# A change to a kernel

A Trainium2 kernel in raw Bass. Each change is traced through the code before it is run; then its result is given, and at the end why.

## The inputs

The reference program's inputs, by name, type and shape:

~~~text
x: float32 [16, 128, 128]
ctx_1024: float32 [16, 77, 128]
L0_attn_Wq: float32 [128, 128]
L0_attn_bq: float32 [128]
L0_attn_Wk: float32 [128, 128]
L0_attn_bk: float32 [128]
L0_attn_Wv: float32 [128, 128]
L0_attn_bv: float32 [128]
L0_attn_Wo: float32 [128, 128]
L0_attn_bo: float32 [128]
L0_attn_rel_table: float32 [129, 8]
L0_xattn_Wq: float32 [128, 1024]
L0_xattn_Wk: float32 [128, 1024]
L0_xattn_Wv: float32 [128, 1024]
L0_xattn_Wo: float32 [1024, 128]
L0_ffn_router_w: float32 [8, 128]
L0_ffn_router_b: float32 [8]
L0_ffn_experts_inter: float32 [7, 128, 512]
L0_ffn_experts_out: float32 [7, 512, 128]
L1_attn_q_w: float32 [128, 128]
L1_attn_k_w: float32 [128, 128]
L1_attn_v_w: float32 [128, 128]
L1_attn_Wq: float32 [16, 16, 8]
L1_attn_Wk: float32 [16, 16, 8]
L1_attn_g_w: float32 [256, 128]
L1_attn_g_b: float32 [256]
L1_attn_base_decay_logits: float32 [16, 16]
L1_attn_out_w: float32 [128, 128]
L1_attn_out_b: float32 [128]
L1_attn_ln_g: float32 [128]
L1_attn_ln_b: float32 [128]
L1_xattn_in_proj_weight: float32 [384, 128]
L1_xattn_in_proj_bias: float32 [384]
L1_xattn_out_proj_weight: float32 [128, 128]
L1_xattn_out_proj_bias: float32 [128]
L1_ffn_w1: float32 [512, 128]
L1_ffn_conv_w: float32 [512, 1, 3]
L1_ffn_conv_b: float32 [512]
L1_ffn_w2: float32 [128, 512]
~~~

## The kernel

This version passes the check below. Parts that the changes do not touch are left out, as marked.

~~~python
from contextlib import ExitStack
import numpy as np
import concourse.bass as bass
from concourse import mybir
F32 = mybir.dt.float32
BF16 = mybir.dt.bfloat16
U32 = mybir.dt.uint32
ALU = mybir.AluOpType
ACT = mybir.ActivationFunctionType
AX = mybir.AxisListType
P = 128
B = 16
C = 77
H = 16
DH = P // H
XH = 64
XC = H * XH // P
# ... lines 18 to 23 left out
CAP = B * P // (E + 1)
SLOTS = E * CAP
R = 16
# ... lines 27 to 32 stand in the diff
          "a0_bv": P, "a0_bq": 1, "a0_bk": 1, "head8": 4}
PART_K = {"c0_wk": H * XH}
PART_B = {"c0_wv": H * XH, "a0_wo": P, "c0_wq": H * XH, "c0_wo": XC * P, "m_router": E + 1}
PART_L = {"a1_wqs": P, "a1_wk": P, "a1_wks": P, "a1_wv": P, "a1_wg": H * R, "a1_rq": 2 * P, "a1_rk": 2 * P,
# ... lines 37 to 51 left out
WL_AT, WL_N = offsets(PART_L)
WF_AT, WF_N = offsets(PART_F)
C_AT, C_N = offsets(COLUMNS)
# ... lines 55 to 72 stand in the diff
    "pe": ("a_t0:12 a_t2:12 rel:14 b_x:13 v0:13 b_s0:12 b_t1:10 a_out:13 b_t2:9 r_rank:13 b_s1:13 r_rank:8 "
            "b_q:13 a_t1:12 rel_last:15 r_rank:9 b_t0:13 b_t2:11 a_t2:14 b_v0:10 a_t1:11 b_t1:13 a_t2:11 "
            "r_rank:6 b_x:11 b_r:8 a_t1:13 b_v1:10 b_v0:9 v0:12 a_t0:11 b_q:10 v0:11 a_t2:13 keys:13 a_t1:15 "
            "a_t2:15 b_t2:13 rel:13 b_t3:9 a_t3:14 b_t3:13 b_q:12 a_t3:13 a_t3:11 b_v1:9 keys:14 b_t3:10 "
# ... lines 77 to 109 left out
    "act": ("b_e0:12 b_t2:9 b_t2:10 b_e3:14 b_e3:10 b_t0:14 a_e3:12 b_qlo:10 a_t2:15 a_e0:12 a_qkv:15 a_t2:12 "
# ... lines 111 to 116 left out
            "v0:10 v0:15 b_qlo:12 r_a:15 b_ln:8 b_e1:12 b_t2:15 b_x:14 a_v:15 a_e2:15 keys:14 b_t2:13 b_e2:12 "
            "keys:15 a_e1:14 r_a:11 r_a:9 b_e1:10 a_e1:12 b_t2:12 b_ln:12 b_r:9 b_e0:14 a_ln:15 keys:12 a_v:12 "
            "b_t2:11 b_t0:12 b_t0:13 a_e2:12 b_t0:11 a_e2:13 b_e0:11 rel2:15 b_e0:13 b_t0:10 b_e2:11 a_ln:11 "
            "b_r:8").split(),
# ... lines 121 to 127 stand in the diff
            "e_st d_s3:1 e_inj d_v:1 d_out:1 e_v d_x:2").split(),
    "dve": ("f_clamp:-1 d_m2:1 d_m3:1 f_silu:-1 c_s0:2 f_q0:-1 c_s1:2 c_st:2 c_ag:2 f_q1:-1 d_add:1 f_q2:-1 "
            "d_st:1 d_ag:1 c_norm:2 f_q3:-1 f_q4:-1 d_n0:1 d_n1:1 D_st:1 D_ag:1 e_div v1:1 d_norm:1 e_add e_st "
            "e_ag d_r1:2 e_norm d_r0:2 f_i0 d_rope:2 f_i1 f_add:-1 f_i2 f_st:-1 f_i3 f_ag:-1 f_i4 f_norm:-1 "
# ... lines 132 to 137 left out
BEGUN1 = dict.fromkeys(("a_qkv", "rel", "rel0", "rel1", "rel2", "rel3", "rel_last", "rel_fill"), 2)
BEGUN2 = {**dict.fromkeys(("c_s0", "c_s1", "c_st", "c_ag", "c_ln", "c_norm", "d_x", "d_qk", "d_gv", "d_gates", "d_gate",
                           "d_sig", "d_fade", "d_r0", "d_r1", "d_rope", "d_rank"), 1), "gather": 2}
def rounds(order, until=B + 24, tail=()):
# ... lines 142 to 148 left out
                yield name, t
    for entry in tail:
        name, _, t = entry.partition(":")
# ... lines 152 to 158 stand in the diff
        def sem(name):
            return ctx.enter_context(nc.semaphore(name))
        bank = [ctx.enter_context(nc.psum_tensor(f"bank{i}", [P, 512], F32)) for i in range(8)]
# ... lines 162 to 179 left out
        def w(name, a=0, b=None):
            for at, t in ((WA_AT, wa), (WK_AT, wk), (WB_AT, wb), (WL_AT, wl)):
                if name in at:
                    lo, hi = at[name]
                    return t[:, lo + a:(hi if b is None else lo + b)]
# ... lines 185 to 193 left out
        x_all = sb("x_all", [P, B, P])
        xT_ld = [sb(f"xT_ld{i}", [P, P]) for i in range(4)]
        cT = sb("ctxT", [P, B, C])
        rext = sb("rext", [P, H, M])
        rel = sb("rel", [P, 2, H, P])
# ... lines 199 to 202 left out
        rl = sb("rl", [P, H])
        sc = sb("sc", [P, H, P])
        pTa = sb("pTa", [P, H, P])
        pTb = sb("pTb", [P, H, P])
# ... lines 207 to 213 stand in the diff
        nmT = sb("nmT", [P, P])
        rba = sb("rba", [P, P])
# ... lines 216 to 260 left out
        t1, t2, qk, eg = (flat0[:, at + i * 2 * P:at + (i + 1) * 2 * P].rearrange("p (c t) -> p c t", c=2)
                          for i in range(4))
# ... lines 263 to 269 stand in the diff
        xd = oTb[:, 2, :]
        y2, xb, xb2, xe = (oTb[:, i, :] for i in (3, 4, 5, 6))
# ... lines 272 to 292 left out
        ld_c, ld_x, ld_keys, ld_xT = sem("ld_c"), sem("ld_x"), sem("ld_keys"), [sem(f"ld_xT{i}") for i in range(4)]
        ld_wa, ld_wb, ld_wl, ld_wf = (sem(f"ld_w{k}") for k in "ablf")
        ld_experts, ld_conv = sem("ld_experts"), sem("ld_conv")
        ld_rel, st_out = ([sem(f"{n}{i}") for i in range(2)] for n in ("ld_rel", "st_out"))
        st_rel, st_zero = sem("st_rel"), sem("st_zero")
        st_xg, st_yg, ld_g = sem("st_xg"), [sem(f"st_yg{i}") for i in range(2)], [sem(f"ld_g{i}") for i in range(3)]
        ld_xg = [sem(f"ld_xg{i}") for i in range(4)]
        pre_pool, pre_act, pre_ones = sem("pre_pool"), sem("pre_act"), sem("pre_ones")
        dve_step, act_step = sem("dve_step"), sem("act_step")
        k0_ps, k0_sb = sem("k0_ps"), sem("k0_sb")
        a_qkv, a_q, a_kv = sem("a_qkv"), sem("a_q"), sem("a_kv")
        r_s, r_mid, r_last, r_lastc, r_left, r_right = (sem(n) for n in (
            "r_s", "r_mid", "r_last", "r_lastc", "r_left", "r_right"))
        scores, maxed, exped = ({k: sem(f"{k}_{n}") for k in "ab"} for n in ("scores", "maxed", "exped"))
        a_turned, a_pT_act, a_pT_dve = sem("a_turned"), sem("a_pT_act"), sem("a_pT_dve")
        b_even, b_pT_act, b_pT_dve = sem("b_even"), sem("b_pT_act"), sem("b_pT_dve")
        values = {k: sem(f"{k}_values") for k in "abde"}
        recips = {k: sem(f"{k}_recips") for k in "abe"}
        oT_ready = {k: sem(f"{k}_oT_ready") for k in "abde"}
        proj = {k: sem(f"{k}_proj") for k in "abdef"}
        var, inv = ({k: sem(f"{k}_{n}") for k in "abcdDef"} for n in ("var", "inv"))
        normed = {k: sem(f"{k}_normed") for k in "abcDef"}
        xT_ps, xT_ready = ({k: sem(f"{k}_{n}") for k in "abcD"} for n in ("xT_ps", "xT_ready"))
# ... lines 316 to 321 stand in the diff
        m_xT, m_xT_act, m_xT_dve, m_up, m_hid_act, m_hid_dve, m_down, m_y_act, m_y_dve = (sem(n) for n in (
# ... lines 323 to 333 stand in the diff
        def run(order, table, begun, until=B + 24, tail=()):
            for name, t in rounds(order, until, tail):
                if t < begun.get(name, 0):
                    continue
                table[name](t)
        block = ctx.enter_context(nc.Block())
        @block.sync
        def _(sp):
            sp.dma_start(wa[:], w_a).then_inc(ld_wa, 16)
            sp.dma_start(xT_ld[0][:], xT_in[0]).then_inc(ld_xT[0], 16)
            sp.dma_start(cT[:], cT_in).then_inc(ld_keys, 16)
            sp.dma_start(xT_ld[1][:], xT_in[1]).then_inc(ld_xT[1], 16)
            sp.dma_start(row_sb[:], rows.partition_broadcast(P)).then_inc(ld_c, 16)
            sp.dma_start(xT_ld[2][:], xT_in[2]).then_inc(ld_xT[2], 16)
            sp.dma_start(xT_ld[3][:], xT_in[3]).then_inc(ld_xT[3], 16)
            def store_rel(t):
                sp.wait_ge(r_left, t + 1)
                sp.wait_ge(r_right, t + 1)
                sp.dma_start(rel_dram[t].rearrange("(i c) -> i c", c=RROW),
                             rext[:, :, :].rearrange("p h m -> p (h m)")).then_inc(st_rel, 16)
            def load_rel(t):
                if t + 2 < B and t >= 2:
                    sp.wait_ge(a_qkv, t - 1)
                    sp.dma_start(xT_ld[(t + 2) % 4][:], xT_in[t + 2]).then_inc(ld_xT[(t + 2) % 4], 16)
                if t == 2:
                    sp.dma_start(wl[:], w_l).then_inc(ld_wl, 16)
                need(sp, maxed["a"], 4 * (t - 1))
                sp.wait_ge(st_rel, 16 * (t + 1))
                skewed = rel_dram[t, P - 1:P - 1 + P * (RROW - 1)].rearrange("(i c) -> i c", c=RROW - 1)
# ... lines 363 to 369 stand in the diff
            sp.dma_start(w2e, w_down).then_inc(ld_experts, 16)
            sp.wait_ge(values["b"], 2 * B)
            sp.dma_start(fw, w_f).then_inc(ld_wf, 16)
            sp.dma_start(wconv, conv[0:3].partition_broadcast(P)).then_inc(ld_conv, 16)
            sp.dma_start(cbias, conv[3:4].partition_broadcast(32)).then_inc(ld_conv, 16)
            sp.wait_ge(st_xg, 16 * 2 * B)
# ... lines 376 to 379 left out
            for k, lo, hi in ((0, 0, 4), (0, 4, 7), (1, 7, 11), (1, 11, 13), (1, 13, 14)):
                sp.wait_ge(m_y_act, (hi + 1) // 2)
                sp.wait_ge(m_y_dve, hi // 2)
                sp.dma_start(yg_dram[(lo + 1) * P:(hi + 1) * P].rearrange("(n p) d -> p n d", p=P), yg[:, lo:hi, :]
                             ).then_inc(st_yg[k], 16)
            def f_store(t):
                sp.wait_ge(normed["f"], t + 1)
                sp.dma_start(out[t], out_sb[t % 2][:]).then_inc(st_out[t % 2], 16)
            run(ORDER2["sp"], {"f_store": f_store}, BEGUN2)
            for i in range(2):
                sp.wait_ge(st_out[i], 16 * B // 2)
        @block.gpsimd
        def _(pool):
# ... lines 393 to 431 left out
            def send(t):
# ... lines 433 to 435 left out
                for k in range(2):
                    G.indirect_dma_start(
                        out=xg_dram, out_offset=bass.IndirectOffsetOnAxis(
                            ap=to_slot[:, 2 * t + k:2 * t + k + 1], axis=0),
                        in_=x_all[:, t, :], in_offset=None).then_inc(st_xg, 16)
# ... lines 441 to 453 left out
            def d_res(t):
# ... lines 455 to 457 left out
                pool.wait_ge(normed["c"], t + 1)
                need(pool, normed["D"], t)
                G.tensor_tensor(xb, x_all[:, t, :], row("a1_bo"), ALU.add).then_inc(xb_ready["d"], 1)
                G.tensor_tensor(xb2, x_all[:, t, :], row("a1_lnb"), ALU.add).then_inc(xb_ready["d"], 1)
            def e_res(t):
                pool.wait_ge(normed["D"], t + 1)
# ... lines 464 to 470 stand in the diff
            G.tensor_tensor(wconv, wconv, fw[:, 0:HID].unsqueeze(1).broadcast_to([P, 3, HID]), ALU.mult
                            ).then_inc(w_ready, 1)
# ... lines 473 to 478 left out
        def _(pe):
            def mm(out_, lhsT, rhs, start=True, stop=True):
                return pe.matmul(out_, lhsT, rhs, start=start, stop=stop)
# ... lines 482 to 485 left out
            def a_qkv_(t):
# ... lines 487 to 490 left out
                mm(bank[2][:, 2 * P:3 * P], xT_ld[t % 4][:], w("a0_wv")).then_inc(a_qkv, 1)
            def rel_last(t):
                pe.wait_ge(a_q, t + 1)
                pe.wait_ge(a_kv, t + 1)
                mm(bank[2][:, 3 * P:3 * P + H], q[t % 3][:], w("a0_rel_last")).then_inc(r_last, 1)
            def rel_scores(t):
                pe.wait_ge(a_kv, t + 1)
                pe.wait_ge(r_lastc, t + 1)
                need(pe, maxed["a"], 4 * (t - 1))
                need(pe, oT_ready["a"], t - 2)
# ... lines 501 to 508 stand in the diff
                    need(pe, k0_sb, n - 3)
                    mm(bank[4 + n % 4][:, 0:(hi - lo) * C], w("c0_wk", c * P, (c + 1) * P),
                       flat[:, lo * C:hi * C]).then_inc(k0_ps, 1)
# ... lines 512 to 517 stand in the diff
                need(pe, a_pT_dve, 2 * t)
                need(pe, r_mid, 4 * min(t + 2, B))
                for i in range(4):
                    mm(bank[i][:], q[t % 3][strip(i), :], kbd[t % 3][strip(i), :, :]).then_inc(scores["a"], 1)
# ... lines 522 to 543 left out
            def a_values(t):
                if t + 1 < B:
                    pe.wait_ge(maxed["a"], 4 * (t + 1) + 1)
# ... lines 547 to 549 left out
                head_sums(bank[0], pTa, P).then_inc(values["a"], 1)
            def a_out(t):
                if t == 0:
                    pe.wait_ge(ld_wb, 16)
                if t + 1 < B:
                    pe.wait_ge(maxed["a"], 4 * (t + 1) + 2)
                pe.wait_ge(oT_ready["a"], t + 1)
# ... lines 557 to 565 stand in the diff
                need(pe, b_pT_act, 2 * t)
                need(pe, b_pT_dve, 2 * t)
                if t == 0:
                    pe.wait_ge(k0_sb, 3 * XC)
                for c in range(XC):
                    last = mm(bank[4 + c // 4][:, (c % 4) * P:(c % 4 + 1) * P], w("c0_wq", c * P, (c + 1) * P), xTb[:])
                    if c % 4 == 3:
                        last.then_inc(b_q, 1)
            def b_scores(j):
                def f(t):
                    pe.wait_ge(b_qhi if j else b_qlo, t + 1)
# ... lines 577 to 579 left out
                    for c in range(4 * j, 4 * j + 4):
                        for i in range(2):
                            last = mm(bank[(4 if j else 6) + i][:, (c % 4) * C:(c % 4 + 1) * C], q0[half(i), c, :],
                                      k0[half(i), t, c, :])
                            if c % 4 == 3:
                                last.then_inc(scores["b"], 1)
                return f
            def b_turn(i):
# ... lines 588 to 600 stand in the diff
                            pe.wait_ge(r_slots, 2 * sum(1 for b in BATCHES if b[1] <= t - 2) - 1)
                    for a in range(4):
                        last = pe.transpose(bank[(6, 7, 4, 5)[i]][0:C, a * P:(a + 1) * P], pB[:, 4 * i + a, :], ident)
                    last.then_inc(turned, 1)
                return f
# ... lines 606 to 612 left out
            def at_key(h):
                return 8 * (h // 8) + 4 * (h % 2) + h % 8 // 2
            def b_values(j):
# ... lines 616 to 621 stand in the diff
                        pe.wait_ge(maxed["b"], 4 * (t + 1) + 1 + 2 * j)
                    for u in range(2):
                        for v in range(2):
# ... lines 625 to 631 stand in the diff
                for c in range(XC):
                    if c % 4 == 0:
                        pe.wait_ge(oT_ready["b"], 2 * t + 1 + c // 4)
# ... lines 635 to 648 stand in the diff
                pe.wait_ge(normed["b"], t + 1)
                if t + 2 < B:
                    pe.wait_ge(maxed["b"], 4 * (t + 3))
# ... lines 652 to 655 left out
                pe.transpose(bank[5][:, 0:P], x_all[:, t, :], ident).then_inc(xT_ps["b"], 1)
            def b_lg(t):
# ... lines 658 to 661 left out
            def rank(t):
# ... lines 663 to 668 left out
                pe.wait_ge(r_pick, sum(1 for b in BATCHES if b[1] <= hi))
                if t + 4 < B:
                    pe.wait_ge(maxed["b"], 4 * (t + 4))
# ... lines 672 to 682 left out
                mm(ps, ones[:], cum[:, before, :].unsqueeze(1).broadcast_to([P, hi - lo, E + 1]), start=False
                   ).then_inc(r_rank, 1)
# ... lines 685 to 697 left out
            run(ORDER1["pe"], {
                "a_qkv": a_qkv_, "rel": rel_scores, "rel_last": rel_last,
# ... lines 700 to 706 stand in the diff
                mm(bank[i][:, 0:(hi - lo) * C], w("c1_wk"), flat[:, lo * C:hi * C]).then_inc(k0_ps, 1)
            idle(3, 15)
            pe.wait_ge(w_sum, 1)
            mm(bank[7][:, 0:2], ones[:], wabs[:]).then_inc(w_mean, 1)
            for n in range(2 * E):
                pe.wait_ge(ld_xg[(n + 2) // 4], 16)
                if n == 0:
                    pe.wait_ge(k0_sb, 3 * XC + 3)
# ... lines 715 to 770 left out
            def d_s3(t):
                if t == 0:
                    idle(6, 1)
                pe.wait_ge(d_masked, 4 * t + 1)
                for c in range(2):
                    last = mm(bank[1][:, c * 2 * P:(c + 1) * 2 * P], kd[strip(3), c, :], qd[strip(3), c, :, :])
                last.then_inc(d_att, 1)
            def d_values(t):
                if t == 0:
                    idle(6, 1)
                pe.wait_ge(d_masked, 4 * t + 4)
# ... lines 782 to 787 left out
                last.then_inc(values["d"], 1)
# ... lines 789 to 791 left out
            def e_x(t):
                pe.wait_ge(normed["D"], t + 1)
                need(pe, oT_ready["e"], t)
                pe.transpose(bank[3][:, 0:P], xD[t % 2], ident).then_inc(xT_ps["D"], 1)
            def e_q_(t):
                if t == B - 1:
                    idle(1, 2)
                pe.wait_ge(xT_ready["D"], t + 1)
                mm(bank[3][:, P:2 * P], w("c1_wq"), xTe).then_inc(b_q, 1)
# ... lines 801 to 807 stand in the diff
            def e_nm(t):
                pe.wait_ge(maxed["b"], 4 * (B + t) + 4)
# ... lines 810 to 818 left out
            def e_values(t):
# ... lines 820 to 823 left out
                head_sums(bank[3], pTe, C).then_inc(values["e"], 1)
# ... lines 825 to 827 left out
            def v1(t):
                pe.wait_ge(exped["b"], 4 * (B + t))
                mm(bank[5][0:C, 0:P], cT[:, t, :], w("c1_wv")).then_inc(v_ps, 1)
            def f_x(t):
                if t >= B - 2:
                    idle(1, 6 if t == B - 1 else 2)
                pe.wait_ge(f_xd, t + 1)
                need(pe, var["f"], t)
                pe.transpose(bank[7][:, 0:P], xd, ident).then_inc(f_xT_ps, 1)
# ... lines 837 to 876 left out
        def _(act):
            A = nc.scalar
# ... lines 879 to 884 left out
            A.dma_start(wb[:], w_b).then_inc(ld_wb, 16)
# ... lines 886 to 891 left out
            def a_q_(t):
                act.wait_ge(a_qkv, t + 1)
                A.activation(q[t % 3][:], bank[2][:, 0:P], ACT.Identity, bias=w("a0_bq")).then_inc(a_q, 1)
            def rel_mid(i):
                def f(t):
# ... lines 897 to 899 left out
                    A.activation(rext[:, 4 * i:4 * i + 4, MAX_REL - 1:MAX_REL - 1 + P],
                                 bank[i][:].rearrange("p (a r) -> p a r", a=4), ACT.Copy).then_inc(r_mid, 1)
                return f
            def key_chunk(n):
# ... lines 904 to 906 left out
                A.activation(k0[:, lo:hi, c, :], bank[4 + n % 4][:, 0:(hi - lo) * C].rearrange(
                    "p (b j) -> p b j", j=C), ACT.Copy, scale=XH ** -0.5).then_inc(k0_sb, 1)
# ... lines 909 to 911 left out
                        key_chunk(n)
            def a_exp(i):
# ... lines 914 to 920 stand in the diff
                def f(t):
                    act.wait_ge(a_turned, 4 * t + i + 1)
                    need(act, values["a"], t)
                    A.activation(pTa[:, 4 * i:4 * i + 4, :], bank[i][:].rearrange("p (a i) -> p a i", a=4), ACT.Copy
                                 ).then_inc(a_pT_act, 1)
                return f
            def head_recips(k, b, dst):
                def f(t):
                    act.wait_ge(values[k], t + 1)
                    step(A.activation(dst, bank[b][:, P:2 * P], ACT.Ln))
                    A.activation(dst, dst, ACT.Exp, scale=-1.0).then_inc(recips[k], 1)
                return f
            def deviation(k):
                def f(t):
                    act.wait_ge(var[k], t + 1)
                    step(A.activation(lnv[k][:], mv[k][:, 1:2], ACT.Ln, bias=eps[:]))
                    A.activation(rstd[k][:], lnv[k][:], ACT.Exp, scale=-0.5).then_inc(inv[k], 1)
                return f
            def copy_T(came, b, dst, ready, lo=0, base=0):
                def f(t):
                    act.wait_ge(came, base + t + 1)
                    A.activation(dst, bank[b][:, lo:lo + P], ACT.Copy).then_inc(ready, 1)
                return f
            def b_qlo_(t):
                act.wait_ge(b_q, 2 * t + 1)
                A.activation(q0[:, 0:4, :], bank[4][:].rearrange("p (c i) -> p c i", c=4), ACT.Copy).then_inc(b_qlo, 1)
            def exp_T(i, b, dst, base=0):
                def f(t):
                    act.wait_ge(turned, 4 * (base + t) + i + 1)
                    A.activation(dst[0:C, 4 * i:4 * i + 4, :], bank[b][0:C, :].rearrange("p (a i) -> p a i", a=4),
                                 ACT.Exp).then_inc(exped["b"], 1)
                return f
            def b_exp(i):
                def f(t):
                    act.wait_ge(maxed["b"], 4 * t + i + 1)
                    part = pB[:, 4 * i:4 * i + 4, :]
                    A.activation(part, part, ACT.Exp).then_inc(exped["b"], 1)
                return f
            def b_turn(i):
                def f(t):
                    act.wait_ge(turned, 4 * t + i + 1)
                    if t == 0:
                        act.wait_ge(st_zero, 32)
                    need(act, values["b"], 2 * (t - 1) + 1 + i // 2)
# ... lines 965 to 974 stand in the diff
                lo, hi = BATCH_AT[t]
                act.wait_ge(r_shift, sum(1 for b in BATCHES if b[1] <= hi))
                A.activation(lg[:, lo:hi, :], lg[:, lo:hi, :], ACT.Exp).then_inc(r_exp, 1)
# ... lines 978 to 992 left out
            run(ORDER1["act"], {
                "keys": last_keys,
                "a_qkv": a_q_, **{f"rel{i}": rel_mid(i) for i in range(4)}, **{f"a_e{i}": a_exp(i) for i in range(4)},
# ... lines 996 to 1002 stand in the diff
            step(A.activation(nloglam[:], loglam[:], ACT.Ln, bias=1.0))
            step(A.activation(loglam[:], nloglam[:], ACT.Copy, scale=-1.0))
# ... lines 1005 to 1018 left out
            def m_y(n):
                act.wait_ge(m_down, n + 1)
                A.activation(yg[:, n, :], bank[3][:, 0:P], ACT.Copy).then_inc(m_y_act, 1)
            def d_gates(t):
                act.wait_ge(d_gv, t + 1)
                need(act, d_qkd, 2 * t)
# ... lines 1025 to 1034 stand in the diff
                act.wait_ge(b_q, 2 * B + t + 1)
# ... lines 1036 to 1044 stand in the diff
                act.wait_ge(f_hT, t + 1)
                A.activation(hqT, bank[7][:], ACT.Copy, bias=-ROUND).then_inc(f_hT_sb, 1)
            c_ln, d_x = deviation("c"), copy_T(xT_ps["c"], 0, xTd, xT_ready["c"])
# ... lines 1048 to 1068 left out
        def _(dve):
            V = nc.vector
            steps = [0]
            def mark(ins):
                steps[0] += 1
                ins.then_inc(dve_step, 1)
                return steps[0]
            def after(count):
                dve.wait_ge(dve_step, count)
# ... lines 1078 to 1095 left out
            def rel_last(t):
                dve.wait_ge(r_last, t + 1)
                need(dve, r_right, t)
                V.tensor_copy(rl[:], bank[2][:, 3 * P:3 * P + H]).then_inc(r_lastc, 1)
            def a_max(j):
# ... lines 1101 to 1115 stand in the diff
                    dve.wait_ge(a_turned, 4 * t + i + 1)
                    need(dve, values["a"], t)
                    V.tensor_copy(pTa[:, 4 * i:4 * i + 4, :], bank[i][:].rearrange("p (a i) -> p a i", a=4)
# ... lines 1119 to 1141 left out
            def norm(k, dst, ready):
                def f(t):
                    dve.wait_ge(inv[k], t + 1)
                    V.tensor_scalar(dst(t), y[k][:], mv[k][:, 0:1], rstd[k][:, 0:1], ALU.subtract, ALU.mult
                                    ).then_inc(ready, 1)
                return f
# ... lines 1148 to 1166 left out
            def b_less(i):
                def f(t):
                    past(f"b_m{i}", t)
                    need(dve, turned, 4 * (t - 1) + i + 1)
                    V.tensor_tensor(pB[:, 4 * i:4 * i + 4, :], bank[(6, 7, 4, 5)[i]][:, 0:4 * C].rearrange(
                        "p (a j) -> p a j", a=4), nmxb[:, 4 * i:4 * i + 4].unsqueeze(2).broadcast_to([P, 4, C]), ALU.add
                        ).then_inc(maxed["b"], 1)
# ... lines 1174 to 1185 left out
            def b_turn(i):
                def f(t):
                    dve.wait_ge(turned, 4 * t + i + 1)
                    if t == 0:
                        dve.wait_ge(st_zero, 32)
                    need(dve, values["b"], 2 * (t - 1) + 1 + i // 2)
                    V.tensor_copy(pTb[0:C, 4 * i:4 * i + 4, :], bank[(6, 7, 4, 5)[i]][0:C, :].rearrange(
                        "p (a i) -> p a i", a=4)).then_inc(b_pT_dve, 1)
                return f
            def b_out(j):
                def f(t):
                    dve.wait_ge(values["b"], 2 * t + j + 1)
# ... lines 1198 to 1206 stand in the diff
            def batch(t):
                lo, hi = BATCH_AT[t]
                return lo, hi, hi - lo, sum(1 for b in BATCHES if b[1] <= hi)
# ... lines 1210 to 1268 left out
            def r_rows(t):
# ... lines 1270 to 1280 left out
                at = mark(V.tensor_tensor(r_slot[:, rows_, :], ranks, each("base"), ALU.add))
# ... lines 1282 to 1319 left out
            V.tensor_tensor(rext[:, :, MAX_REL - 1 + P:M], rl[:].unsqueeze(2).broadcast_to([P, H, MAX_REL]),
                            ones[:, 0:1].unsqueeze(2).broadcast_to([P, H, MAX_REL]), ALU.mult).then_inc(r_right, 1)
# ... lines 1322 to 1327 left out
            run(ORDER1["dve"], {
                "a_qkv": a_kv_, "rel_last": rel_last, "a_m0": a_max(0), "a_m1": a_max(1), "a_t1": a_turn(1),
                "a_t3": a_turn(3), "a_div": divide("a", 0, rba[:], oTa[:]),
                "a_add": add("a", 1, lambda t: x_all[:, t, :]), "a_st": stats_("a"), "a_ag": moments("a"), "a_ln": a_norm,
                "b_qhi": b_qhi_, **{f"b_m{i}": b_max(i) for i in range(4)},
                **{f"b_l{i}": b_less(i) for i in range(4)},
# ... lines 1334 to 1340 stand in the diff
                dve.wait_ge(k0_ps, 3 * XC + i + 1)
                n = (hi - lo) * C
                V.scalar_tensor_tensor(
                    out=k1bd[:, :, lo * C:hi * C], in0=bank[i][:, 0:n].unsqueeze(1).broadcast_to([P, 4, n]),
                    scalar=col("c1_bk"), in1=head8s[:].unsqueeze(2).broadcast_to([P, 4, n]), op0=ALU.add,
                    op1=ALU.mult).then_inc(k0_sb, 1)
            dve.wait_ge(ld_wf, 16)
            step(V.tensor_reduce(wabs[:, 0:1], fw[:, 0:HID], AX.X, ALU.add, apply_absolute_value=True))
            V.tensor_reduce(wabs[:, 1:2], fw[:, HID:2 * HID], AX.X, ALU.add, apply_absolute_value=True).then_inc(w_sum, 1)
# ... lines 1350 to 1418 left out
            def d_keys(t):
                dve.wait_ge(d_rank, t + 1)
                dve.wait_ge(d_faded, t + 1)
                V.tensor_tensor(kd, bank[0][:, 2 * P:4 * P].rearrange("p (c t) -> p c t", c=2), eg, ALU.mult
                                ).then_inc(d_qkd, 1)
            def d_mask(i):
                def f(t):
                    dve.wait_ge(d_att, 4 * t + i + 1)
                    V.tensor_tensor(scd[:, 4 * i:4 * i + 4, :], bank[(1, 2, 0, 1)[i]][:].rearrange(
                        "p (a t) -> p a t", a=4), const("causal").unsqueeze(1).broadcast_to([P, 4, P]), ALU.mult
                        ).then_inc(d_masked, 1)
# ... lines 1430 to 1441 left out
            def d_norm(t):
                dve.wait_ge(inv["D"], t + 1)
                V.tensor_scalar(xD[t % 2], y["d"][:], mv["D"][:, 0:1], rstd["D"][:, 0:1], ALU.subtract, ALU.mult
                                ).then_inc(normed["D"], 1)
            def e_out(t):
# ... lines 1447 to 1453 stand in the diff
                def f(t):
                    if i == 0:
                        if k == "f_i":
                            dve.wait_ge(normed["e"], t + 1)
# ... lines 1458 to 1471 left out
            def f_i3(t):
                past("f_i2", t)
                need(dve, f_xT_ps, t)
                keep("f_i3", t, V.tensor_scalar(xd, xE[t % 2][:], scol[:, 2:3], ROUND, ALU.mult, ALU.add))
            def f_i4(t):
# ... lines 1477 to 1483 stand in the diff
                V.tensor_scalar(ftmp, fs, scol[:, 5:6], ROUND, ALU.mult, ALU.add).then_inc(f_hq, 1)
            def f_q4(t):
# ... lines 1486 to 1492 left out
                                                        in1=xE[t % 2][:], op0=ALU.mult, op1=ALU.add))
            def f_norm(t):
# ... lines 1495 to 1505 stand in the diff
                ternary(i)
            m_turn(1)
# ... lines 1508 to 1564 left out
def kernel(**inputs):
# ... lines 1566 to 1578 left out
    rank = {}
# ... lines 1580 to 1583 left out
        rank[name] = bd.reshape(P, H * R)
# ... lines 1585 to 1628 left out
    nc = bacc.Bacc("TRN2", target_bir_lowering=False, num_devices=1)
    args = [nc.dram_tensor(k, v.shape, F32, kind="ExternalInput").ap() for k, v in arrays.items()]
    out = nc.dram_tensor("out", (B, P, P), F32, kind="ExternalOutput").ap()
# ... lines 1632 to 1637 stand in the diff
~~~

## The check

Each version is built for the chip and then run in the instruction-level simulator with its race detector on. The run must end, and the outputs must be finite and agree with the reference within bounds. A version can fail by a data race, a semaphore race, a deadlock, NaN or inf, wrong values, a read of memory that it has not written, or a refusal by the build. The simulator fills memory that was never written with NaN and refuses most reads of bytes that still belong to an earlier tile. The race detector takes semaphore waits and drains, with what follows from them, as order. Queue order serves between TensorE's matmuls and transposes, except in the row-tile case below; on another engine it does not order a compute instruction's write after an earlier compute instruction's read, whatever the distance. It also counts as data races, when nothing orders them, two engines on one PSUM bank and 32-partition quadrant, reads included; two matmuls from different row tiles of one tiling mode into one bank and quadrant; and two Pool instructions in which different Q7 cores both read or both write the same 16 partitions, the cores being counted from each operand's start partition. A wait on an engine's compute instruction covers its earlier compute instructions. Most reads of SBUF or PSUM bytes last written under another tensor's name are refused, padding included.

## Change 1, to the kernel above

~~~diff
--- before.py
+++ after.py
@@ -27,6 +27,7 @@
 MID = P // 2
 EPS = 1e-5
 EXP_MAX = 1e18
+FAR = 3e38
 ROUND = 1.5 * 2.0 ** 23
 QMAX = 127.0
 PART_A = {"a0_wq": P, "a0_wk": P, "a0_wv": P, "a0_rel": 4 * P, "a0_rel_last": H,
@@ -55,18 +56,21 @@
 R_AT, R_N = offsets(ROWS)
 K_AT, K_N = offsets(CONSTS)
 BATCHES = ((0, 8), (8, 13), (13, 15), (15, 16))
+CHUNKS_EARLY = ((0, 1), (2, 3))
+CHUNK_AT = {0: 4, 2: 5, 4: 6, 6: 7, 8: 8, 10: 9}
+EARLY = 2 * sum(len(part) for part in CHUNKS_EARLY)
 BATCH_AT = {hi - 1: (lo, hi) for lo, hi in BATCHES}
 ORDER1 = {
-    "pe": ("a_t2:1 a_t3:1 b_t1:-1 b_t2:-1 b_t3:-1 a_s:2 keys:2 b_q a_v:1 b_s0 b_s1 a_qkv:4 b_v0:-1 b_v1:-1 "
+    "pe": ("a_t2:1 a_t3:1 b_t1:-1 b_t2:-1 b_t3:-1 a_s:2 keys:2 v_early:2 b_q a_v:1 b_s0 b_s1 a_qkv:4 b_v0:-1 b_v1:-1 "
             "a_out:1 b_out:-1 rel_last:4 b_r:-2 v0 b_lg:-2 rel:4 b_x:1 a_t0:2 a_t1:2 r_rank:-3 b_t0").split(),
-    "dve": ("a_t3 b_t1:-2 b_t3:-2 a_m0:1 b_qhi:-1 a_m1:1 b_m0:-1 b_m1:-1 b_l0:-1 b_m2:-1 b_l1:-1 b_l2:-1 a_div "
+    "dve": ("a_t3 b_t1:-2 b_t3:-2 a_m0:1 b_qhi:-1 a_m1:1 v_early:1 b_m0:-1 b_m1:-1 b_l0:-1 b_m2:-1 b_l1:-1 b_l2:-1 a_div "
             "b_norm:-3 b_u0:-2 b_m3:-1 b_u1:-2 a_qkv:3 b_l3:-1 b_sum0:-1 a_add b_rec0:-1 a_st rel_last:3 "
             "b_add:-2 a_ag b_sum1:-1 a_ln r_p1:-4 r_n:-5 b_lg:-3 r_w:-19 r_a:-3 r_b:-4 b_st:-2 r_s:-3 r_p0:-3 "
             "b_rec1:-1 b_ag:-2 v0:-1 a_t1:1 r_rows:-4 r_c:-4").split(),
-    "act": ("a_e0:4 b_qlo:2 a_e1:4 a_e2:4 a_v:3 a_qkv:6 b_e0:2 keys:4 b_e1:2 a_e3:4 b_e2:2 b_e3:2 b_r a_ln:3 "
+    "act": ("a_e0:4 b_qlo:2 a_e1:4 a_e2:4 keys:4 a_v:3 a_qkv:6 b_e0:2 b_e1:2 a_e3:4 b_e2:2 b_e3:2 b_r a_ln:3 "
             "v0:2 r_a rel0:6 rel1:6 b_x:3 rel2:6 rel3:6 a_t0:4 b_ln:1 b_t0:2 a_t2:4 b_t2:2").split(),
     "pool": "b_n0:1 b_n1:1 r_send:-9 rel_fill:5".split(),
-    "sp": "load_rel:5 store_rel:6".split(),
+    "sp": "load_rel:5 v_early:4 v_late:2 v_load:4 store_rel:6".split(),
 }
 UNTIL1 = 14
 TAIL1 = {
@@ -121,7 +125,7 @@
     "pool": ("rel_fill:14 r_send:5 b_n1:11 r_send:6 r_send:3 b_n0:15 b_n0:13 b_n1:15 r_send:7 r_send:4 r_send:8 "
             "rel_fill:15 b_n0:12 r_send:9 r_send:1 r_send:10 r_send:11 b_n1:13 r_send:12 b_n1:14 r_send:13 "
             "b_n0:14 b_n1:12 r_send:14 b_n0:11 r_send:15 r_send:0 r_send:2").split(),
-    "sp": "load_rel:15 store_rel:14 load_rel:14 store_rel:15".split(),
+    "sp": "load_rel:15 store_rel:14 load_rel:14 store_rel:15 v_load:14 v_load:15".split(),
 }
 ORDER2 = {
     "pe": ("v1 f_turn:-2 e_out:-1 d_qk:1 e_x d_gv:1 f_down:-2 e_q d_rank:1 f_x:-1 e_s f_up:-1 e_nm d_s01:1 "
@@ -152,7 +156,7 @@
         if int(t) >= left.get(name, 0):
             yield name, int(t)
 def decoder(nc, x_in, xT_in, cT_in, w_a, w_k, w_b, w_l, w_f, w_up, w_down, columns, rows, conv, consts, out,
-            rel_dram, xg_dram, yg_dram):
+            rel_dram, xg_dram, yg_dram, v_dram):
     with ExitStack() as ctx:
         def sb(name, shape, dt=F32):
             return ctx.enter_context(nc.sbuf_tensor(name, shape, dt))
@@ -207,7 +211,8 @@
         q0 = sb("q0", [P, XC, P])
         oTb = sb("oTb", [P, XC, P])
         rb = early[:, 0:XC * P].rearrange("p (c i) -> p c i", c=XC)
-        v0 = sb("v0", [P, H, XH])
+        v0 = [sb(f"v0{i}", [P, H, XH]) for i in range(2)]
+        vs = [sb(f"vs{i}", [P, H * XH]) for i in range(2)]
         nmxa = sb("nmxa", [P, H])
         nmxb, sumb, recb = sb("nmxb", [P, H]), sb("sumb", [P, H]), sb("recb", [P, H])
         nmb = sb("nmb", [P, P])
@@ -263,7 +268,7 @@
         qd = kbd[0][:, :, :].rearrange("p (c a) t -> p c a t", c=2)
         kd = kbd[1][:, 0:2, :]
         he = kbd[2][:, :, :].rearrange("p a t -> p (a t)")
-        fw = v0[:, :, :].rearrange("p h d -> p (h d)")
+        fw = v0[0][:, :, :].rearrange("p h d -> p (h d)")
         fs = q0[:, 0:4, :].rearrange("p h i -> p (h i)")
         ftmp = q0[:, 4:8, :].rearrange("p h i -> p (h i)")
         hqT = oTb[:, 0:2, :].rearrange("p h i -> p (h i)").bitcast(BF16)
@@ -316,6 +321,7 @@
         b_q, b_qlo, b_qhi = sem("b_q"), sem("b_qlo"), sem("b_qhi")
         nm_ps, nm_sb, turned = (sem(n) for n in ("nm_ps", "nm_sb", "turned"))
         v_ps, v_lo, v_hi = sem("v_ps"), sem("v_lo"), sem("v_hi")
+        st_v, ld_v = ([sem(f"{n}{i}") for i in range(2)] for n in ("st_v", "ld_v"))
         logits, lg_sb = sem("logits"), sem("lg_sb")
         r_shift, r_exp, r_pick, r_rank, r_slots = (sem(n) for n in ("r_shift", "r_exp", "r_pick", "r_rank", "r_slots"))
         r_cum = sem("r_cum")
@@ -323,11 +329,15 @@
             "m_xT", "m_xT_act", "m_xT_dve", "m_up", "m_hid_act", "m_hid_dve", "m_down", "m_y_act", "m_y_dve"))
         w_sum, w_mean, w_ready = (sem(n) for n in ("w_sum", "w_mean", "w_ready"))
         xb_ready = {k: sem(f"xb_{k}") for k in "de"}
-        d_qk, d_gv, d_gate0, d_gate1, d_gate, d_faded, d_v, d_rope, d_rank, d_qkd, d_att, d_masked = (sem(n) for n in (
-            "d_qk", "d_gv", "d_gate0", "d_gate1", "d_gate", "d_faded", "d_v", "d_rope", "d_rank", "d_qkd", "d_att",
+        d_qk, d_gv, d_gate, d_faded, d_v, d_rope, d_rank, d_qkd, d_att, d_masked = (sem(n) for n in (
+            "d_qk", "d_gv", "d_gate", "d_faded", "d_v", "d_rope", "d_rank", "d_qkd", "d_att",
             "d_masked"))
-        f_xd, f_xT_ps, f_xT, f_h, f_e, f_e1, f_sig, f_hq, f_hT, f_hT_sb = (sem(n) for n in (
-            "f_xd", "f_xT_ps", "f_xT", "f_h", "f_e", "f_e1", "f_sig", "f_hq", "f_hT", "f_hT_sb"))
+        f_xd, f_xT_ps, f_xT, f_h, f_sig, f_hq, f_hT, f_hT_sb = (sem(n) for n in (
+            "f_xd", "f_xT_ps", "f_xT", "f_h", "f_sig", "f_hq", "f_hT", "f_hT_sb"))
+        def chunks_late(t):
+            return sum(1 for r in CHUNK_AT if r <= t)
+        def chunk_rows(n):
+            return min(P, B * C - n * P)
         def need(eng, s, value):
             if value > 0:
                 eng.wait_ge(s, value)
@@ -363,7 +373,28 @@
                 sp.dma_start(rel[:, t % 2, 0:H - 1, :], skewed[:, 0:(H - 1) * M].rearrange(
                     "i (h m) -> i h m", m=M)[:, :, 0:P]).then_inc(ld_rel[t % 2], 16)
                 sp.dma_start(rel[:, t % 2, H - 1, :], skewed[:, (H - 1) * M:(H - 1) * M + P]).then_inc(ld_rel[t % 2], 16)
-            run(ORDER1["sp"], {"store_rel": store_rel, "load_rel": load_rel}, BEGUN1, UNTIL1, TAIL1["sp"])
+            def store_chunk(n):
+                k = chunk_rows(n)
+                sp.dma_start(v_dram[n * P:n * P + k], vs[n % 2][0:k, :]).then_inc(st_v[n % 2], 16)
+            def store_early(t):
+                if t < len(CHUNKS_EARLY):
+                    for n in CHUNKS_EARLY[t]:
+                        sp.wait_ge(v_hi, 2 * n + 2)
+                        store_chunk(n)
+            def store_late(t):
+                if t in CHUNK_AT:
+                    sp.wait_ge(v_lo, chunks_late(t))
+                    sp.wait_ge(v_hi, EARLY + chunks_late(t))
+                    store_chunk(CHUNK_AT[t])
+            def load_v(t):
+                last = ((t + 1) * C - 1) // P
+                for i in range(2):
+                    need(sp, st_v[i], 16 * ((last + 2 - i) // 2))
+                need(sp, values["b"], 2 * (t - 1))
+                sp.dma_start(v0[t % 2][0:C, :, :].rearrange("p h d -> p (h d)"), v_dram[t * C:(t + 1) * C]
+                             ).then_inc(ld_v[t % 2], 16)
+            run(ORDER1["sp"], {"store_rel": store_rel, "load_rel": load_rel, "v_early": store_early, "v_late": store_late,
+                               "v_load": load_v}, BEGUN1, UNTIL1, TAIL1["sp"])
             sp.wait_ge(st_rel, 16 * B)
             sp.dma_start(w1e, w_up).then_inc(ld_experts, 16)
             sp.wait_ge(maxed["a"], 4 * B)
@@ -464,7 +495,7 @@
                 need(pool, var["e"], t)
                 G.tensor_tensor(xe, xD[t % 2], row("c1_bo"), ALU.add).then_inc(xb_ready["e"], 1)
             def d_fade(t):
-                pool.wait_ge(d_gate, t + 1)
+                pool.wait_ge(d_gate, 3 * t + 3)
                 G.tensor_tensor(eg, eg, dk, ALU.mult).then_inc(d_faded, 1)
             pool.wait_ge(ld_conv, 32)
             pool.wait_ge(w_ready, 2)
@@ -501,8 +532,11 @@
                 need(pe, var["a"], t - 2)
                 for i in range(4):
                     mm(bank[i][:], q[t % 3][strip(i), :], w("a0_rel")[strip(i), :]).then_inc(r_s, 1)
+            cTf = cT[:, :, :].rearrange("p b j -> p (b j)")
             def keys(first, end):
                 pe.wait_ge(ld_keys, 32)
+                if first == 21:
+                    pe.wait_ge(v_hi, 4)
                 flat = cT[:, :, :].rearrange("p b j -> p (b j)")
                 for n in range(first, end):
                     c, (lo, hi) = n // 3, ((0, 6), (6, 11), (11, 16))[n % 3]
@@ -512,6 +546,23 @@
             def last_keys(t):
                 if t < 2:
                     keys(18 + 3 * t, 21 + 3 * t)
+            def early_values(t):
+                if t >= len(CHUNKS_EARLY):
+                    return
+                if t == 0:
+                    pe.wait_ge(ld_wb, 16)
+                for n in CHUNKS_EARLY[t]:
+                    for i in range(2):
+                        h = 2 * n + i
+                        if t == 0 and h < 3:
+                            pe.wait_ge(k0_sb, 18 + h)
+                        elif t == 0:
+                            pe.wait_ge(k0_sb, 21)
+                        else:
+                            pe.wait_ge(k0_sb, 3 * XC)
+                            pe.wait_ge(v_hi, 4)
+                        mm(bank[4 + (h + 1) % 4][0:P, :], cTf[:, n * P:(n + 1) * P], w("c0_wv", i * 512, (i + 1) * 512)
+                           ).then_inc(v_ps, 1)
             def a_scores(t):
                 pe.wait_ge(a_kv, t + 1)
                 need(pe, a_pT_act, 2 * t)
@@ -557,9 +608,10 @@
                 mm(bank[1][:, 0:P], oTa[:], w("a0_wo")).then_inc(proj["a"], 1)
             def b_x(t):
                 pe.wait_ge(normed["a"], t + 1)
-                need(pe, v_lo, t)
+                need(pe, v_lo, chunks_late(t - 1))
                 if t == 0:
                     pe.wait_ge(k0_sb, 3 * XC)
+                    pe.wait_ge(v_hi, 8)
                 pe.transpose(bank[6][:, 0:P], x1[t % 3][:], ident).then_inc(xT_ps["a"], 1)
             def b_q_(t):
                 pe.wait_ge(xT_ready["a"], t + 1)
@@ -588,13 +640,13 @@
                 def f(t):
                     pe.wait_ge(b_even, 2 * t + 1 + i // 2)
                     if i == 0:
-                        pe.wait_ge(v_lo, t + 1)
+                        pe.wait_ge(v_lo, chunks_late(t))
                         if t + 1 < B:
                             pe.wait_ge(xT_ready["a"], t + 2)
                     if i == 1:
                         need(pe, var["b"], t)
                     if i == 2:
-                        pe.wait_ge(v_hi, t + 1)
+                        pe.wait_ge(v_hi, EARLY + chunks_late(t))
                     if i == 3:
                         need(pe, lg_sb, t - 1)
                         if t - 3 in BATCH_AT and t + 1 < B:
@@ -616,6 +668,7 @@
                 def f(t):
                     if t == B - 2 and j == 0:
                         idle(3, 6)
+                    pe.wait_ge(ld_v[t % 2], 16 * (t // 2 + 1))
                     pe.wait_ge(b_pT_act, 2 * t + 1 + j)
                     pe.wait_ge(b_pT_dve, 2 * t + 1 + j)
                     if t + 1 < B:
@@ -625,7 +678,7 @@
                             for s in range(4):
                                 h = 4 * (2 * j + u) + s
                                 last = mm(bank[4 if j else 6][strip(s), (2 * u + v) * P:(2 * u + v + 1) * P],
-                                          v0[0:C, h, 32 * v:32 * v + 32], pTb[0:C, at_key(h), :])
+                                          v0[t % 2][0:C, h, 32 * v:32 * v + 32], pTb[0:C, at_key(h), :])
                     last.then_inc(values["b"], 1)
                 return f
             def b_out(t):
@@ -635,14 +688,15 @@
                     last = mm(bank[7][:, 0:P], oTb[:, c, :], w("c0_wo", c * P, (c + 1) * P), start=(c == 0),
                               stop=(c == XC - 1))
                 last.then_inc(proj["b"], 1)
-            def v0_(t):
-                if t == 0:
-                    pe.wait_ge(ld_wb, 16)
-                    pe.wait_ge(k0_sb, 3 * XC)
+            def late_values(t):
+                if t not in CHUNK_AT:
+                    return
+                n, k = CHUNK_AT[t], chunk_rows(CHUNK_AT[t])
                 for i in range(2):
                     pe.wait_ge(maxed["b"], 4 * t + 1 + 2 * i)
                     need(pe, oT_ready["b"], 2 * (t - 1) + 1 + i)
-                    mm(bank[4 if i else 6][0:C, :], cT[:, t, :], w("c0_wv", i * 512, (i + 1) * 512)).then_inc(v_ps, 1)
+                    mm(bank[4 if i else 6][0:k, :], cTf[:, n * P:n * P + k], w("c0_wv", i * 512, (i + 1) * 512)
+                       ).then_inc(v_ps, 1)
             def b_r(t):
                 if t == B - 1:
                     idle(3, 5)
@@ -700,7 +754,7 @@
                 "keys": last_keys, "a_s": a_scores, **{f"a_t{i}": a_turn(i) for i in range(4)}, "a_v": a_values, "a_out": a_out,
                 "b_x": b_x, "b_q": b_q_, "b_s0": b_scores(0), "b_s1": b_scores(1), **{f"b_t{i}": b_turn(i) for i in range(4)},
                 "b_v0": b_values(0), "b_v1": b_values(1), "b_out": b_out,
-                "v0": v0_, "b_r": b_r, "b_lg": b_lg, "r_rank": rank}, BEGUN1, UNTIL1, TAIL1["pe"])
+                "v_early": early_values, "v0": late_values, "b_r": b_r, "b_lg": b_lg, "r_rank": rank}, BEGUN1, UNTIL1, TAIL1["pe"])
             pe.wait_ge(ld_wl, 16)
             flat = cT[:, :, :].rearrange("p b j -> p (b j)")
             for i, (lo, hi) in enumerate(((0, 6), (6, 11), (11, 16))):
@@ -801,7 +855,7 @@
             def e_scores(t):
                 pe.wait_ge(b_qlo, B + t + 1)
                 need(pe, var["e"], t)
-                pe.wait_ge(v_hi, B + t + 1)
+                pe.wait_ge(v_hi, EARLY + len(CHUNK_AT) + t + 1)
                 for i in range(4):
                     mm(bank[3 + i][:, 0:4 * C], qe[strip(i), :], k1bd[strip(i), :, t * C:(t + 1) * C]
                        ).then_inc(scores["b"], 1)
@@ -914,7 +968,7 @@
                 def f(t):
                     act.wait_ge(maxed["a"], 4 * t + i + 1)
                     for h in range(4 * i, 4 * i + 4):
-                        last = A.activation(sc[:, h, :], sc[:, h, :], ACT.Exp, bias=nmxa[:, h:h + 1])
+                        last = A.activation(sc[:, h, :], sc[:, h, :], ACT.Exp, bias=nmxa[:, h:h + 1], scale=-1.0)
                     last.then_inc(exped["a"], 1)
                 return f
             def a_turn(i):
@@ -965,10 +1019,13 @@
                     A.activation(pTb[0:C, 4 * i:4 * i + 4, :], bank[(6, 7, 4, 5)[i]][0:C, :].rearrange(
                         "p (a i) -> p a i", a=4), ACT.Copy).then_inc(b_pT_act, 1)
                 return f
-            def v0_(t):
-                act.wait_ge(v_ps, 2 * t + 1)
-                A.activation(v0[0:C, 0:8, :], bank[6][0:C, :].rearrange("p (h d) -> p h d", d=XH), ACT.Copy
-                             ).then_inc(v_lo, 1)
+            def late_values(t):
+                if t not in CHUNK_AT:
+                    return
+                n, k = CHUNK_AT[t], chunk_rows(CHUNK_AT[t])
+                act.wait_ge(v_ps, EARLY + 2 * chunks_late(t) - 1)
+                act.wait_ge(st_v[n % 2], 16 * (n // 2))
+                A.activation(vs[n % 2][0:k, 0:512], bank[6][0:k, :], ACT.Copy).then_inc(v_lo, 1)
             def route(t):
                 if t not in BATCH_AT:
                     return
@@ -996,7 +1053,7 @@
                 "a_t0": a_turn(0), "a_t2": a_turn(2), "a_v": head_recips("a", 0, rba[:]), "a_ln": deviation("a"),
                 "b_x": copy_T(xT_ps["a"], 6, xTb[:], xT_ready["a"]), "b_qlo": b_qlo_,
                 **{f"b_e{i}": b_exp(i) for i in range(4)},
-                "b_t0": b_turn(0), "b_t2": b_turn(2), "b_ln": deviation("b"), "v0": v0_,
+                "b_t0": b_turn(0), "b_t2": b_turn(2), "b_ln": deviation("b"), "v0": late_values,
                 "b_r": copy_T(xT_ps["b"], 5, xTr[:], xT_ready["b"]), "r_a": route}, BEGUN1, UNTIL1, TAIL1["act"])
             dlo = C_AT["a1_decay"][0]
             step(A.activation(loglam[:], col_sb[:, dlo:dlo + 2], ACT.Exp, scale=-1.0))
@@ -1025,10 +1082,10 @@
                 for c in range(2):
                     last = A.activation(eg[:, c, :], bank[2][:, c * P:(c + 1) * P], ACT.Exp, bias=ngb[:, c:c + 1],
                                         scale=-1.0)
-                last.then_inc(d_gate0, 1)
+                last.then_inc(d_gate, 1)
                 A.activation(heads(vd), by_head(bank[2][:, 2 * P:3 * P]), ACT.Copy).then_inc(d_v, 1)
             def d_sig(t):
-                act.wait_ge(d_gate1, t + 1)
+                act.wait_ge(d_gate, 3 * t + 2)
                 step(A.activation(eg, eg, ACT.Ln, bias=1.0))
                 A.activation(eg, eg, ACT.Exp, scale=-1.0).then_inc(d_gate, 1)
             def e_q_(t):
@@ -1036,9 +1093,9 @@
                 A.activation(qe, bank[3][:, P:2 * P], ACT.Identity, bias=col("c1_bq")).then_inc(b_qlo, 1)
             def f_exp(t):
                 act.wait_ge(f_h, t + 1)
-                A.activation(he, bank[7][:], ACT.Exp, scale=-1.0).then_inc(f_e, 1)
+                A.activation(he, bank[7][:], ACT.Exp, scale=-1.0).then_inc(f_sig, 1)
             def f_sig_(t):
-                act.wait_ge(f_e1, t + 1)
+                act.wait_ge(f_sig, 3 * t + 2)
                 step(A.activation(he, he, ACT.Ln, bias=1.0))
                 A.activation(he, he, ACT.Exp, scale=-1.0).then_inc(f_sig, 1)
             def f_turn(t):
@@ -1101,15 +1158,14 @@
                 def f(t):
                     if j == 0:
                         dve.wait_ge(ld_rel[t % 2], 32 * (t // 2 + 1))
-                    part = [slice(4 * i, 4 * i + 4) for i in (2 * j, 2 * j + 1)]
-                    for i in range(2):
-                        dve.wait_ge(scores["a"], 4 * t + 2 * j + i + 1)
-                        added = mark(V.tensor_tensor(sc[:, part[i], :], bank[2 * j + i][:].rearrange(
-                            "p (a j) -> p a j", a=4), rel[:, t % 2, part[i], :], ALU.add))
-                    for i in range(2):
-                        after(added - 1 + i)
-                        V.tensor_reduce(nmxa[:, part[i]], sc[:, part[i], :], AX.X, ALU.max, negate=True
-                                        ).then_inc(maxed["a"], 1)
+                    for i in (2 * j, 2 * j + 1):
+                        dve.wait_ge(scores["a"], 4 * t + i + 1)
+                        for a in range(4):
+                            h = 4 * i + a
+                            last = V.tensor_tensor_reduce(
+                                out=sc[:, h, :], in0=bank[i][:, a * P:(a + 1) * P], in1=rel[:, t % 2, h, :], scale=-1.0,
+                                scalar=FAR, op0=ALU.add, op1=ALU.min, accum_out=nmxa[:, h:h + 1])
+                        last.then_inc(maxed["a"], 1)
                 return f
             def a_turn(i):
                 def f(t):
@@ -1198,9 +1254,21 @@
                     V.tensor_copy(oTb[:, 4 * j:4 * j + 4, :], bank[4 if j else 6][:].rearrange(
                         "p (c i) -> p c i", c=4)).then_inc(oT_ready["b"], 1)
                 return f
-            def v0_(t):
-                dve.wait_ge(v_ps, 2 * t + 2)
-                V.tensor_copy(v0[0:C, 8:16, :], bank[4][0:C, :].rearrange("p (h d) -> p h d", d=XH)).then_inc(v_hi, 1)
+            def early_values(t):
+                if t < len(CHUNKS_EARLY):
+                    for n in CHUNKS_EARLY[t]:
+                        for i in range(2):
+                            h = 2 * n + i
+                            dve.wait_ge(v_ps, h + 1)
+                            need(dve, st_v[n % 2], 16 * (n // 2))
+                            V.tensor_copy(vs[n % 2][:, i * 512:(i + 1) * 512], bank[4 + (h + 1) % 4][:]).then_inc(v_hi, 1)
+            def late_values(t):
+                if t not in CHUNK_AT:
+                    return
+                n, k = CHUNK_AT[t], chunk_rows(CHUNK_AT[t])
+                dve.wait_ge(v_ps, EARLY + 2 * chunks_late(t))
+                dve.wait_ge(st_v[n % 2], 16 * (n // 2))
+                V.tensor_copy(vs[n % 2][0:k, 512:1024], bank[4][0:k, :]).then_inc(v_hi, 1)
             def b_lg(t):
                 dve.wait_ge(logits, t + 1)
                 V.tensor_tensor(lg[:, t, :], bank[5][:, P:P + E + 1], row("m_rb"), ALU.add).then_inc(lg_sb, 1)
@@ -1334,7 +1402,7 @@
                 "b_t1": b_turn(1), "b_t3": b_turn(3), "b_sum0": b_sum(0), "b_sum1": b_sum(1), "b_rec0": b_recips(0), "b_rec1": b_recips(1),
                 "b_u0": b_out(0), "b_u1": b_out(1), "b_add": add("b", 7, lambda t: x1[t % 3][:]),
                 "b_st": stats_("b"), "b_ag": moments("b"),
-                "b_norm": norm("b", lambda t: x_all[:, t, :], normed["b"]), "v0": v0_, "b_lg": b_lg,
+                "b_norm": norm("b", lambda t: x_all[:, t, :], normed["b"]), "v_early": early_values, "v0": late_values, "b_lg": b_lg,
                 "r_a": r_shift_, "r_s": r_soft, "r_p0": r_pick_(0), "r_p1": r_pick_(1),
                 "r_b": r_both, "r_n": r_count, "r_rows": r_rows, "r_c": r_slots_, "r_w": r_pass}, BEGUN1, UNTIL1, TAIL1["dve"])
             for i, (lo, hi) in enumerate(((0, 6), (6, 11), (11, 16))):
@@ -1447,7 +1515,7 @@
                 dve.wait_ge(xb_ready["e"], t + 1)
                 add("e", 4, lambda t: xe)(t)
             def v1(t):
-                dve.wait_ge(v_ps, 2 * B + t + 1)
+                dve.wait_ge(v_ps, EARLY + 2 * len(CHUNK_AT) + t + 1)
                 V.tensor_tensor(heads(ve[t % 2][:])[0:C], by_head(bank[5][0:C, 0:P]), by_head(row("c1_bv")[0:C, :]),
                                 ALU.add).then_inc(v_hi, 1)
             def amount(k, c0, i):
@@ -1477,7 +1545,7 @@
                 past("f_i3", t)
                 V.tensor_scalar(xd, xd, ROUND, scol[:, 1:2], ALU.subtract, ALU.mult).then_inc(f_xd, 1)
             def f_silu(t):
-                dve.wait_ge(f_sig, t + 1)
+                dve.wait_ge(f_sig, 3 * t + 3)
                 keep("f_silu", t, V.tensor_tensor(fs, bank[7][:], he, ALU.mult))
             def f_q3(t):
                 past("f_q2", t)
@@ -1495,11 +1563,11 @@
                 need(dve, st_out[t % 2], 16 * (t // 2))
                 norm("f", lambda t: out_sb[t % 2][:], normed["f"])(t)
             def d_gate_(t):
-                dve.wait_ge(d_gate0, t + 1)
-                V.tensor_scalar(eg, eg, EXP_MAX, None, ALU.min).then_inc(d_gate1, 1)
+                dve.wait_ge(d_gate, 3 * t + 1)
+                V.tensor_scalar(eg, eg, EXP_MAX, None, ALU.min).then_inc(d_gate, 1)
             def f_clamp(t):
-                dve.wait_ge(f_e, t + 1)
-                V.tensor_scalar(he, he, EXP_MAX, None, ALU.min).then_inc(f_e1, 1)
+                dve.wait_ge(f_sig, 3 * t + 1)
+                V.tensor_scalar(he, he, EXP_MAX, None, ALU.min).then_inc(f_sig, 1)
             c_norm = norm("c", lambda t: x_all[:, t, :], normed["c"])
             mean_sizes()
             for i in range(2):
@@ -1632,6 +1700,7 @@
     rel_dram = nc.dram_tensor("rel_dram", (B, P * RROW), F32, kind="Internal").ap()
     xg_dram = nc.dram_tensor("xg_dram", (SLOTS + 2 * B * P, P), F32, kind="Internal").ap()
     yg_dram = nc.dram_tensor("yg_dram", (SLOTS + P, P), F32, kind="Internal").ap()
-    decoder(nc, *args, out, rel_dram, xg_dram, yg_dram)
+    v_dram = nc.dram_tensor("v_dram", (B * C, H * XH), F32, kind="Internal").ap()
+    decoder(nc, *args, out, rel_dram, xg_dram, yg_dram, v_dram)
     r = run_bass_kernel_spmd(nc, [arrays], core_ids=[0])
     return r.results[0]["out"].reshape(B, P, P)
~~~

### Trace

1. Hunks in order.
 - `FAR = 3e38`; `CHUNKS_EARLY`, `CHUNK_AT`, `EARLY` = 8.
 - ORDER1: `v_early` on pe, dve, sp; `v_late`, `v_load` on sp; ACT `keys:4` moved earlier. The sp tail gains v_load.
 - `v0` becomes two buffers; new `vs` pair, `v_dram`, `st_v`, `ld_v`; `fw` lies on v0[0].
 - d_gate0/1 fold into d_gate, f_e/f_e1 into f_sig.
 - SP stores chunks and loads v0. PE makes 128-row chunks in banks 4-7 (early) or 6/4 (late). `b_x`, `b_turn`, `b_values` waits change.
 - `a_max` becomes `tensor_tensor_reduce`, with the sign flipped in `a_exp`. Counts change in `v1` and `e_scores`.

2. Chunk arithmetic. B*C = 16*77 = 1232, so chunks n = 0..9, with chunk 9 holding 80 rows. Early takes 0-3; CHUNK_AT takes 4..9 at t = 0,2,..,10. All ten are covered once.

3. d_gate. ACT raises it to 3t+1, DVE waits that and makes 3t+2, ACT `d_sig` waits 3t+2 and makes 3t+3, Pool waits 3t+3. Could `d_gates(t+1)` increment early? It has `need(act, d_qkd, 2 * t)`, and `d_keys` waits `d_faded`, which follows Pool's wait. So the steps are serial. f_sig has the same shape: f_exp 3t+1, clamp 3t+2, sigmoid 3t+3, f_silu waits 3t+3. The next f_exp waits f_h, whose matmul overwrites bank 7 that `f_silu` reads; the printed lines do not show f_up's own wait, but the fold changes no order there.

4. a_max. out = -(score + rel); the accumulator is the minimum from 3e38, that is -max. `a_exp` computes exp(-sc + nmxa) = exp(score - max), so values agree. One PSUM tensor input (in0) and one SBUF input are legal for VectorE by the Trainium skill's PSUM page. Four heads per bank, one increment, 4 per t: maxed["a"] keeps its count. sc and nmxa reuse: `a_scores` waits a_pT_act and a_pT_dve at 2t, after transposes that read the exps. Removed `mark` calls only lower a build-time count that `after` takes from the same counter.

5. Early matmuls. h = 0..3 use banks 5,6,7,4; keys 17,18,19,20 last used 5,6,7,4. Waits are k0_sb 18,19,20,21, which are exactly those evacuations. keys(1) uses 5,6,7 for n = 21..23 after `if first == 21: pe.wait_ge(v_hi, 4)`. Part 1 (h = 4..7) waits k0_sb 24 and v_hi 4. `b_x(0)` waits v_hi 8 before bank 6, and b_q(0) follows it into 4 and 5. Bank hazards close.

6. vs reuse. The copy of chunk 2 waits st_v[0] ≥ 16, chunk 4 waits 32, chunk 9 waits st_v[1] ≥ 64 (chunks 1,3,5,7). Each slot has only one store in flight, which respects the DMA page's rule about shared semaphores. Stores wait v_hi 2n+2 early, and both v_lo k and v_hi 8+k late. v_ps: ACT 8+2k-1, DVE 8+2k, matching the i = 0, 1 matmuls.

7. Loads. load_v(t) for t = 0, 7, 15: last = 0, 4, 9. The even count is (last+2)//2 = 1, 3, 5 and the odd count (last+1)//2 = 0, 2, 5: right. The v0[t%2] overwrite waits values["b"] 2(t-1), i.e. b_values(t-2) complete. b_values waits ld_v 16*(t//2+1). Only partitions 0:C are read, and they are written. `fw` reuses v0[0] under the same name after values["b"] reaches 2B.

8. Does SP order deadlock? In SP round R-2: load_rel(R+3), v_late(R), v_load(R+2), store_rel(R+4). v_load(R+2) waits b_values(R), which PE reaches in its round R+1. Before that PE does a_s(R+3), needing rel_mid(R+4). If rext needs the earlier store first, that is store_rel(R+3), behind v_load(R+1), which needs b_values(R-1) in PE round R. That comes before. a_max(R+3) needs load_rel(R+3), which stands ahead of v_load(R+2); a_qkv(R+5) needs xT issued by the same load_rel. No cycle.
 Chunks against loads: v_load(6) needs chunk 4 (t=0), v_load(9) chunk 6 (t=4), v_load(13) chunk 8 (t=8), v_load(14) chunk 9 (t=10). Each stands earlier on SP.

9. Startup. SP round -4: load_rel(1), v_early(0), v_load(0), store_rel(2). v_early(0) waits DVE copies that follow a_max(0), needing load_rel(0), issued earlier. PE's early matmuls wait only ACT key chunks, and ACT `keys` now follows a_e2, which needs only a_max. Round -3: v_early(1) follows load_rel(2), whose store_rel(2) precedes it; chunk 2's copy needs chunk 0's store, already issued. Progress holds.

10. Removed gates: on odd t and t > 10 `late_values` returns, dropping waits on maxed["b"] and oT_ready["b"]. Is b_x(t+1) into bank 6 still ordered after DVE reads there? In round R, b_v0(R-1) waits maxed["b"] 4R+1 and b_v1 4R+3; b_out(R-1) waits oT_ready["b"] 2(R-1)+1 and +2. All precede b_x(R+1) in PE's order. b_turn(2) into bank 4 is covered by the same two, and b_turn(0) still waits xT_ready["a"] t+2. The skill's PSUM bank-collision rule is met through waits. For t = 14, 15 the tail's order is partly left out, so b_x(15) against b_out(13) is not visible.

11. Tail check for SP and Pool: the pool tail lists r_send:5 then 6 before lower ones, which fits rounds to 13, so v_load:4 reaches 15 before the tail and no load is skipped. The `v0` entries up to t = 10 are also inside the rounds.

12. Later counts: v1 waits v_ps 8+12+t+1 and raises v_hi from 14; e_scores waits 8+6+t+1. Right. Semaphores: four added, four removed. SBUF grows by one v0 and two vs, 4 KiB each, 12 KiB; the total cannot be formed from the printed lines.

13. Weighing. No fault was followed to failure. The riskiest new access is the DMA into v0[t%2] from v_dram, closed by `need(sp, st_v[i], ...)` and `need(sp, values["b"], 2 * (t - 1))`. Residual doubt lies in the hidden PE tail order and the SBUF total. The forecast is a pass.

Verdict before the run: it passes the check (chance of passing: 79 in 100).

### Result

The version passed the check.

## Why change 1 passed

A near version deadlocked:

~~~text
DeadlockException: Deadlock detected!
simulate(): machine quiescent with 42 timeline(s) still parked — deadlock:
  core 0 I-373: parked on SemWait { wait: SyncWait { sync_type: semaphore, id: 140, ant_name: Some("r_mid"), wait_mode: sem_ge_imm, wait_value: Some(12), wait_reg: None }, receive_overhead_ns: 35 }
  core 0 I-7117: parked on SemWait { wait: SyncWait { sync_type: semaphore, id: 136, ant_name: Some("a_qkv"), wait_mode: sem_ge_imm, wait_value: Some(3), wait_reg: None }, receive_overhead_ns: 8 }
[cut]
~~~

From that version to this one:

~~~diff
--- before.py
+++ after.py
@@ -68,5 +68,5 @@
             "b_add:-2 a_ag b_sum1:-1 a_ln r_p1:-4 r_n:-5 b_lg:-3 r_w:-19 r_a:-3 r_b:-4 b_st:-2 r_s:-3 r_p0:-3 "
             "b_rec1:-1 b_ag:-2 v0:-1 a_t1:1 r_rows:-4 r_c:-4").split(),
-    "act": ("a_e0:4 b_qlo:2 a_e1:4 a_e2:4 a_v:3 a_qkv:6 b_e0:2 keys:4 b_e1:2 a_e3:4 b_e2:2 b_e3:2 b_r a_ln:3 "
+    "act": ("a_e0:4 b_qlo:2 a_e1:4 a_e2:4 keys:4 a_v:3 a_qkv:6 b_e0:2 b_e1:2 a_e3:4 b_e2:2 b_e3:2 b_r a_ln:3 "
             "v0:2 r_a rel0:6 rel1:6 b_x:3 rel2:6 rel3:6 a_t0:4 b_ln:1 b_t0:2 a_t2:4 b_t2:2").split(),
     "pool": "b_n0:1 b_n1:1 r_send:-9 rel_fill:5".split(),
~~~

The change adds `v_early` to PE, and its matmuls wait on key chunks that ACT evacuates; ACT's order must put those evacuations before anything needing later PE work.

PE in round -2 runs a_s(0), keys(0), v_early(0) and, further on, a_qkv(2). In v_early(0), h = 1 waits `k0_sb` 19, which ACT's `keys` at t = 0 supplies (round -4). The near version's ACT string has `a_qkv:6` before `keys:4`. In round -4 that is a_q_(2), waiting `a_qkv` 3, from PE's a_qkv(2), behind the blocked v_early(0). That is a cycle. The message's parked wait on `a_qkv` 3 fits it; the waiting engine is not named, so ACT is likely. The parked `r_mid` 12 is downstream: 12 needs `rel_mid` at t = 2, later on ACT.

Here `keys:4` stands straight after `a_e2:4`. Those exps need only a_max(0), fed by a_s(0), which PE issues before v_early(0). The same move also clears `a_v:3`: ACT's a_v(0) would hold keys(1), while PE's a_v(0) follows v_early(1), which waits `k0_sb` 24. The old kernel could keep the old ACT order because no PE value matmul stood there. The rule, that engines consume their streams in order, comes from the code and the message.

On a chip. No chip run of this version is shown, and a pass in the simulator leaves that open.

The trace in hindsight. Step 9 decided it, by placing ACT `keys` after `a_e2`, but it never compared `keys` with ACT's `a_qkv:6` and `a_v:3`, the two entries whose position matters.

Step 9 is false in "PE's early matmuls wait only ACT key chunks": v_early(0) also waits `ld_wb` 16, and v_early(1) also waits `v_hi` 4, which DVE raises.

Steps 8 and 10 rested partly on unseen lines (rext reuse, the tail order of b_x(15) and b_out(13)), and step 11 inferred the end of the rounds from the tail with `rounds` left out. The pass settles these doubts and the SBUF total for this build.

To carry over. When work added to one in-order engine waits on another engine's results, check on that other engine that nothing ahead of the producing entry waits for work queued behind the new wait, using real round offsets for the first trips.
